# A change to a kernel

A Trainium2 kernel in Tile for eight cores. Each change is traced through the code before it is run; then its result is given, and at the end why.

## The inputs

From the reference program:

~~~python
kernel_name = 'mk_macaron_d1_jaxref_r8_17dc33'
~~~

The reference program's inputs, by name, type and shape, before any split over the cores:

~~~text
L0_attn_x: bfloat16 [8, 512, 128]
L0_attn_W_attn: bfloat16 [384, 128]
L0_attn_W_proj: bfloat16 [128, 128]
L0_attn_lora_attn_A: bfloat16 [128, 64]
L0_attn_lora_attn_B: bfloat16 [64, 384]
L0_attn_lora_proj_A: bfloat16 [128, 64]
L0_attn_lora_proj_B: bfloat16 [64, 128]
L0_attn_bn_gamma: bfloat16 [384]
L0_attn_bn_beta: bfloat16 [384]
L0_ffn_gate_w: bfloat16 [32, 128]
L0_ffn_gate_up_w: bfloat16 [32, 128, 128]
L0_ffn_down_w: bfloat16 [32, 128, 64]
~~~

## The kernel

This version passes the check below.

~~~python
import concourse.bass as bass
import concourse.tile as tile
from concourse import mybir
from concourse.masks import make_identity
F32 = mybir.dt.float32
BF16 = mybir.dt.bfloat16
ALU = mybir.AluOpType
ACT = mybir.ActivationFunctionType
AX = mybir.AxisListType
PSUM = bass.MemoryType.PSUM
EPS = 1e-5
NEG = -1.0e30
P = 128
def input_shard_spec():
    eight = ("core_a", "core_b", "hbm")
    return {"L0_attn_x": (eight, None, None),
            "L0_ffn_gate_up_w": (None, eight, None),
            "L0_ffn_down_w": (None, None, eight)}
def kernel(tc, ins, outs):
    nc = tc.nc
    x_in = ins["L0_attn_x"]
    out = outs[0]
    groups = [list(range(8))]
    from contextlib import ExitStack
    with ExitStack() as st:
        cst = st.enter_context(tc.sbuf_pool(name="cst", bufs=1))
        wk = st.enter_context(tc.sbuf_pool(name="wk", bufs=1))
        rot = st.enter_context(tc.sbuf_pool(name="rot", bufs=8))
        pg = st.enter_context(tc.tile_pool(name="pg", bufs=2, space=PSUM))
        pu = st.enter_context(tc.tile_pool(name="pu", bufs=2, space=PSUM))
        py = st.enter_context(tc.tile_pool(name="py", bufs=2, space=PSUM))
        pm = st.enter_context(tc.tile_pool(name="pm", bufs=2, space=PSUM))
        x_sb = cst.tile([P, 2, 2, 128], BF16, name="x_sb")
        nc.sync.dma_start(out=x_sb[:].rearrange("p h i c -> p h (i c)"),
                          in_=x_in[0].rearrange("(h p i) c -> p h (i c)", h=2, i=2))
        wgu = cst.tile([P, 2, 2, 128], BF16, name="wgu")
        gu_d = ins["L0_ffn_gate_up_w"]
        for t in range(2):
            nc.sync.dma_start(out=wgu[:, t].rearrange("p b h -> p (b h)"),
                              in_=gu_d[:, t * 8:(t + 1) * 8, :].rearrange("e (k b) h -> e k (b h)", k=4))
        gate_sb = cst.tile([32, 128], BF16, name="gate_sb")
        nc.sync.dma_start(out=gate_sb[:], in_=ins["L0_ffn_gate_w"][:, :])
        dwn = cst.tile([P, 32, 8], BF16, name="dwn")
        with nc.allow_non_contiguous_dma("short rows"):
            nc.sync.dma_start(out=dwn[:], in_=ins["L0_ffn_down_w"].rearrange("e h d -> h e d"))
        wat = cst.tile([P, 3, 128], BF16, name="wat")
        la = cst.tile([P, 64], BF16, name="la")
        lb = cst.tile([64, 384], BF16, name="lb")
        wpr = cst.tile([P, 128], BF16, name="wpr")
        pa = cst.tile([P, 64], BF16, name="pa")
        pb = cst.tile([64, 128], BF16, name="pb")
        gam = cst.tile([P, 3], BF16, name="gam")
        bet = cst.tile([P, 3], BF16, name="bet")
        def load_attn():
            nc.sync.dma_start(out=wat[:], in_=ins["L0_attn_W_attn"].rearrange("(i j) c -> i j c", j=3))
            nc.sync.dma_start(out=la[:], in_=ins["L0_attn_lora_attn_A"][:, :])
            nc.sync.dma_start(out=lb[:], in_=ins["L0_attn_lora_attn_B"][:, :])
            nc.sync.dma_start(out=wpr[:], in_=ins["L0_attn_W_proj"][:, :])
            nc.sync.dma_start(out=pa[:], in_=ins["L0_attn_lora_proj_A"][:, :])
            nc.sync.dma_start(out=pb[:], in_=ins["L0_attn_lora_proj_B"][:, :])
            with nc.allow_non_contiguous_dma("gamma/beta"):
                nc.sync.dma_start(out=gam[:], in_=ins["L0_attn_bn_gamma"].rearrange("(g p) -> p g", p=P))
                nc.sync.dma_start(out=bet[:], in_=ins["L0_attn_bn_beta"].rearrange("(g p) -> p g", p=P))
        nc.scalar.preload_act_table_set("natural_log_exp_and_others")
        ident = cst.tile([P, 128], BF16, name="ident")
        make_identity(nc, ident[:])
        cmat = cst.tile([P, 128], BF16, name="cmat")
        nc.gpsimd.tensor_scalar_add(cmat[:], ident[:], -1.0 / 128)
        epsb = cst.tile([P, 1], F32, name="epsb")
        nc.gpsimd.memset(epsb[:], EPS)
        mhalf = cst.tile([P, 4], F32, name="mhalf")
        nc.gpsimd.memset(mhalf[:], -0.5)
        identf = cst.tile([P, 128], F32, name="identf")
        msk = cst.tile([P, 2, 2, 128], BF16, name="msk")
        def late_consts():
            nc.gpsimd.tensor_copy(identf[:], ident[:])
            nc.gpsimd.memset(msk[:], 0.0)
            for i in range(2):
                for k in range(2):
                    nc.gpsimd.affine_select(out=msk[:, i, k, :], in_=msk[:, i, k, :], pattern=[[-1, 128]],
                                            compare_op=ALU.is_ge, fill=NEG, base=(0 if k <= i else -1),
                                            channel_multiplier=1)
        wT = [cst.tile([P, 8, 2, 128], BF16, name=f"wT{t}") for t in range(2)]
        dT = cst.tile([P, 8, 2, 128], BF16, name="dT")
        myw = [cst.tile([P, 2, 128], BF16, name=f"myw{t}") for t in range(2)]
        myd = cst.tile([P, 2, 128], BF16, name="myd")
        def prep_w(t, copy):
            ps = (pg, pu)[t].tile([P, 2, 128], BF16, tag="gu"[t], name=f"wt{t}")
            for b in range(2):
                nc.tensor.transpose(ps[:, b, :], wgu[:, t, b, :], ident[:])
            copy(myw[t][:], ps[:])
        pd = pg.tile([P, 2, 128], BF16, tag="g")
        def prep_d_pe():
            dwv = dwn[:].rearrange("h e (k b) -> h b (e k)", k=4)
            for b in range(2):
                nc.tensor.transpose(pd[:, b, :], dwv[:, b, :], ident[:])
        def share(cc, sem, dst, src):
            return cc.remote_dma_broadcast_einops(
                dst[:].rearrange("p r b h -> p r (b h)"), src[:].rearrange("p b h -> p (b h)"),
                remote_sem=sem, repeat="R p f -> S p R f")
        def ln_stats(src, n, nm):
            st6 = wk.tile([P, n, 6], F32, name="st6" + nm)
            mv = wk.tile([P, n, 2], F32, name="mv" + nm)
            for i in range(n):
                nc.vector.bn_stats(out=st6[:, i, :], in_=src[i])
            for i in range(n):
                nc.vector.bn_aggr(out=mv[:, i, :], in_=st6[:, i, :])
            return mv
        def ln_rstd(mv, n, nm, on_act):
            rs = wk.tile([P, n], F32, name="rs" + nm)
            nmr = wk.tile([P, n], F32, name="nmr" + nm)
            if on_act:
                lv = wk.tile([P, n], F32, name="lv" + nm)
                nc.scalar.activation(lv[:], mv[:, :, 1], ACT.Ln, bias=epsb[:])
                nc.scalar.activation(rs[:], lv[:], ACT.Exp, scale=-0.5)
            else:
                ve = wk.tile([P, n], F32, name="ve" + nm)
                nc.vector.tensor_scalar_add(ve[:], mv[:, :, 1], EPS)
                nc.gpsimd.tensor_tensor(rs[:], ve[:], mhalf[:, :n], op=ALU.pow)
            nc.vector.scalar_tensor_tensor(nmr[:], mv[:, :, 0], -1.0, rs[:], op0=ALU.mult, op1=ALU.mult)
            return rs, nmr
        def ln_apply(src, mv, rs, nmr, o, zT, nm, engs=("dve", "act")):
            z = wk.tile([P, 2, 128], BF16, name="z" + nm)
            def norm():
                for i in range(2):
                    k = o + i
                    if engs[i] == "act":
                        nc.scalar.activation(z[:, i, :], src[k], ACT.Identity, bias=nmr[:, k:k + 1],
                                             scale=rs[:, k:k + 1])
                    else:
                        eng = nc.vector if engs[i] == "dve" else nc.gpsimd
                        eng.tensor_scalar(z[:, i, :], src[k], mv[:, k, 0:1], rs[:, k:k + 1],
                                          op0=ALU.subtract, op1=ALU.mult)
            def flip(copy=nc.vector.tensor_copy):
                pz = pm.tile([P, 2, 128], BF16, tag="m")
                for i in range(2):
                    nc.tensor.transpose(pz[:, i, :], z[:, i, :], ident[:])
                copy(zT, pz[:].rearrange("p i t -> p (i t)"))
            return norm, flip
        gateT = cst.tile([P, 32], BF16, name="gateT")
        gateC = cst.tile([P, 2, 32], BF16, name="gateC")
        def router(n, nm, zTs, gT, use_exp, rs=None):
            r = {}
            def logits():
                r["pl"] = pl = pm.tile([P, n, 32], F32, tag="m", name="pl" + nm)
                for i in range(n):
                    for k, g in enumerate(gT):
                        nc.tensor.matmul(pl[:, i, :], zTs[i // 2][:, (i % 2) * 128:(i % 2 + 1) * 128], g,
                                         start=(k == 0), stop=(k == len(gT) - 1))
            def top8():
                pl = r["pl"]
                m8 = wk.tile([P, n, 8], F32, name="m8" + nm)
                r["rep"] = rep = wk.tile([P, n, 32], F32, name="rep" + nm)
                r["lg"] = lg = wk.tile([P, n, 32], F32, name="lg" + nm)
                for i in range(n):
                    nc.vector.max(out=m8[:, i, :], in_=pl[:, i, :])
                nc.vector.tensor_tensor(lg[:], pl[:], m8[:, :, 0:1].to_broadcast([P, n, 32]), op=ALU.subtract)
                if rs is not None:
                    nc.vector.tensor_tensor(lg[:], lg[:], rs[:].unsqueeze(2).to_broadcast([P, n, 32]),
                                            op=ALU.mult)
                for i in range(n):
                    nc.vector.match_replace(out=rep[:, i, :], in_to_replace=m8[:, i, :],
                                            in_values=pl[:, i, :], imm_value=NEG)
            def act():
                r["ex"] = ex = wk.tile([P, n, 32], F32, name="ex" + nm)
                if use_exp:
                    r["ins"] = nc.scalar.activation(ex[:], r["lg"][:], ACT.Exp)
                else:
                    r["th"] = th = wk.tile([P, n, 32], F32, name="th" + nm)
                    r["ins"] = nc.scalar.activation(th[:], r["lg"][:], ACT.Tanh, scale=0.5)
            def weights1():
                ex = r["ex"]
                if not use_exp:
                    th = r["th"]
                    dn = wk.tile([P, n, 32], F32, name="dn" + nm)
                    nc.vector.tensor_scalar(dn[:], th[:], -1.0, 1.0, op0=ALU.mult, op1=ALU.add)
                    nc.vector.reciprocal(dn[:], dn[:])
                    nc.vector.scalar_tensor_tensor(ex[:], th[:], 1.0, dn[:], op0=ALU.add, op1=ALU.mult)
            def weights2():
                ex = r["ex"]
                nc.vector.scalar_tensor_tensor(ex[:], r["rep"][:], 0.1 * NEG, ex[:], op0=ALU.is_lt, op1=ALU.mult)
                r["sm"] = sm = wk.tile([P, n], F32, name="sm" + nm)
                nc.vector.tensor_reduce(out=sm[:], in_=ex[:], axis=AX.X, op=ALU.add)
                nc.vector.reciprocal(sm[:], sm[:])
            def weights3():
                cb = wk.tile([P, n, 32], BF16, name="cb" + nm)
                nc.vector.scalar_tensor_tensor(cb[:], r["ex"][:], 0.5,
                                               r["sm"][:].unsqueeze(2).to_broadcast([P, n, 32]),
                                               op0=ALU.mult, op1=ALU.mult)
                r["cbx"] = cbx = wk.tile([P, n, 32, 4], BF16, name="cbx" + nm)
                nc.vector.tensor_copy(cbx[:], cb[:].unsqueeze(3).to_broadcast([P, n, 32, 4]))
            def spread():
                pw = pm.tile([P, n, 128], BF16, tag="m", name="pw" + nm)
                r["wbs"] = []
                for i in range(n):
                    nc.tensor.transpose(pw[:, i, :], r["cbx"][:, i].rearrange("p e k -> p (e k)"), ident[:])
                for hh in range(n // 2):
                    wbc = wk.tile([P, 256], BF16, name=f"wbc{nm}{hh}")
                    nc.vector.tensor_copy(wbc[:], pw[:, 2 * hh:2 * hh + 2, :].rearrange("p i t -> p (i t)"))
                    r["wbs"].append(wbc)
            return r, [logits, top8, act, weights1, weights2, weights3, spread]
        def ffn_front(jj, zT, act_u):
            g = pg.tile([P, 2, 256], F32, tag="g")
            u = pu.tile([P, 2, 256], F32, tag="u")
            for b in range(2):
                nc.tensor.matmul(g[:, b, :], wT[jj % 2][:, jj // 2, b, :], zT, start=True, stop=True)
            for b in range(2):
                nc.tensor.matmul(u[:, b, :], wT[jj % 2][:, 4 + jj // 2, b, :], zT, start=True, stop=True)
            s = rot.tile([P, 2, 256], BF16, tag="s")
            last = nc.scalar.activation(s[:], g[:], ACT.Silu)
            t = rot.tile([P, 2, 256], BF16, tag="t")
            if act_u:
                ub = rot.tile([P, 2, 256], BF16, tag="ub")
                nc.scalar.copy(ub[:], u[:])
                nc.vector.tensor_tensor(t[:], s[:], ub[:], op=ALU.mult)
            else:
                nc.vector.tensor_tensor(t[:], s[:], u[:], op=ALU.mult)
            return t, last
        def ffn_h(t, wbc, pool_h):
            h = rot.tile([P, 2, 256], BF16, tag="h")
            eng = nc.gpsimd if pool_h else nc.vector
            eng.tensor_tensor(h[:], t[:], wbc[:].unsqueeze(1).to_broadcast([P, 2, 256]), op=ALU.mult)
            return h
        def ffn_y(jj, h, y, started):
            for b in range(2):
                for i in range(2):
                    nc.tensor.matmul(y[:, i, :], h[:, b, i * 128:(i + 1) * 128], dT[:, jj, b, :],
                                     start=(not started and jj == 0 and b == 0 and i == 0),
                                     stop=(jj == 7 and b == 1), skip_group_check=True)
        LAG_H = 1
        ORDERED = {mybir.EngineType.PE, mybir.EngineType.DVE, mybir.EngineType.Activation}
        ALL4 = ORDERED | {mybir.EngineType.Pool}
        def ffn_stream(zTs, wbs, y, started, hooks, pool_h, act_u, lag):
            ts, hs = [], {}
            last = None
            for n in range(20):
                if n < 16:
                    t, last = ffn_front(n % 8, zTs[n // 8], n in act_u)
                    ts.append(t)
                m = n - LAG_H
                if 0 <= m < 16 and m not in pool_h:
                    hs[m] = ffn_h(ts[m], wbs()[m // 8], False)
                for f in hooks.get(n, ()):
                    f()
                if m in pool_h:
                    hs[m] = ffn_h(ts[m], wbs()[m // 8], True)
                for m in range(16):
                    if m + lag[m] == n:
                        ffn_y(m % 8, hs[m], y[m // 8], started)
            return last
        x_t = [x_sb[:, 0, 0, :], x_sb[:, 0, 1, :], x_sb[:, 1, 0, :], x_sb[:, 1, 1, :]]
        xT = wk.tile([P, 512], BF16, name="xT")
        zTa = [wk.tile([P, 256], BF16, name=f"zTa{h}") for h in range(2)]
        ys = [py.tile([P, 2, 128], F32, tag="y", name=f"y1{h}") for h in range(2)]
        warm = pg.tile([P, 128], F32, tag="g", name="warm")
        def busy(n):
            for _ in range(n):
                nc.tensor.matmul(warm[:], ident[:], ident[:], start=True, stop=True)
        order = tc.manual_schedule(engines=ALL4)
        order.__enter__()
        st6 = wk.tile([P, 4, 6], F32, name="st6a")
        mv = wk.tile([P, 4, 2], F32, name="mva")
        busy(3)
        px = pm.tile([P, 4, 128], BF16, tag="m")
        for i in range(4):
            nc.tensor.transpose(px[:, i, :], x_t[i], ident[:])
        prep_w(0, nc.scalar.copy)
        prep_w(1, nc.scalar.copy)
        nc.scalar.copy(xT[:], px[:].rearrange("p i t -> p (i t)"))
        for i in range(4):
            nc.vector.bn_stats(out=st6[:, i, :], in_=x_t[i])
        ps = pm.tile([P, 32], BF16, tag="m")
        nc.tensor.transpose(ps[:], gate_sb[:], ident[:32, :32])
        nc.vector.tensor_copy(gateT[:], ps[:])
        busy(4)
        pc = pu.tile([P, 32], F32, tag="u")
        nc.tensor.matmul(pc[:], cmat[:], gateT[:], start=True, stop=True)
        for i in range(4):
            nc.vector.bn_aggr(out=mv[:, i, :], in_=st6[:, i, :])
        nc.vector.tensor_copy(gateC[:, 0, :], pc[:])
        nc.vector.tensor_tensor(gateC[:, 1, :], pc[:], gateC[:, 0, :], op=ALU.subtract)
        rs, nmr = ln_rstd(mv, 4, "a", True)
        r1, rst = router(4, "a", [xT[:, 0:256], xT[:, 256:512]], [gateC[:, 0, :], gateC[:, 1, :]], True, rs)
        an0, af0 = ln_apply(x_t, mv, rs, nmr, 0, zTa[0][:], "a0")
        an1, af1 = ln_apply(x_t, mv, rs, nmr, 2, zTa[1][:], "a1", ("pool", "pool"))
        an0()
        busy(5)
        rst[0]()
        rst[1]()
        busy(6)
        prep_d_pe()
        af0(nc.scalar.copy)
        nc.scalar.copy(myd[:], pd[:])
        with tc.collective(replica_groups=groups, shared_outs=[wT[0][:], wT[1][:], dT[:]], sems=3) as cc:
            sems = cc.sems
            incs = [share(cc, sems[t], wT[t], myw[t]) for t in range(2)]
            an1()
            incs.append(share(cc, sems[2], dT, myd))
            trigger = cc.last_trigger
            cc.wait_inc(sems[0], incs[0], acquire=[wT[0][:]])
            late_consts()
            cc.wait_inc(sems[1], incs[1], acquire=[wT[1][:]])
            cc.wait_inc(sems[2], incs[2], acquire=[dT[:]])
        with tc.issue_after(trigger.ins):
            load_attn()
        rst[2]()
        ld0 = nc.scalar.preload_act_table_set("silu_and_others")
        for h in range(2):
            nc.tensor.matmul(ys[h][:].rearrange("p i c -> p (i c)"), ident[:],
                             x_sb[:, h].rearrange("p i c -> p (i c)"),
                             start=True, stop=False, skip_group_check=True)
        busy(5)
        rst[3]()
        rst[4]()
        rst[5]()
        sel9 = cst.tile([72, 9], F32, name="sel9")
        sel = cst.tile([72, 6], F32, name="sel")
        def prep_sel():
            nc.vector.tensor_reduce(out=sel9[:], in_=identf[:72, :72].rearrange("p (r s) -> p s r", s=9),
                                    axis=AX.X, op=ALU.add)
            nc.vector.tensor_scalar_mul(sel[:, 0:3], sel9[:, 0:6:2], 0.125)
            nc.vector.tensor_scalar_mul(sel9[:, 6:9], sel9[:, 6:9], 0.125)
            nc.vector.scalar_tensor_tensor(sel[:, 3:6], sel9[:, 1:6:2], 0.125, sel9[:, 6:9],
                                           op0=ALU.mult, op1=ALU.add)
        wm = cst.tile([P, 3, 128], BF16, name="wm")
        wmT = cst.tile([P, 128, 3], BF16, name="wmT")
        wcT = cst.tile([P, 128], BF16, name="wcT")
        wmTf = wmT[:].rearrange("p i j -> p (i j)")
        laT = cst.tile([64, 128], BF16, name="laT")
        paT = cst.tile([64, 128], BF16, name="paT")
        wmpT = cst.tile([P, 128], BF16, name="wmpT")
        def prep_a0():
            ps = pm.tile([64, 2, 128], BF16, tag="m")
            nc.tensor.transpose(ps[:, 0, :], la[:], ident[:])
            nc.tensor.transpose(ps[:, 1, :], pa[:], ident[:])
            nc.scalar.copy(laT[:], ps[:, 0, :])
            nc.scalar.copy(paT[:], ps[:, 1, :])
        def prep_a1():
            ps = pm.tile([P, 384], F32, tag="m")
            nc.tensor.matmul(ps[:], ident[:], wat[:].rearrange("p j c -> p (j c)"), start=True, stop=False)
            nc.tensor.matmul(ps[:], laT[:], lb[:], start=False, stop=True)
            nc.scalar.copy(wm[:].rearrange("p j c -> p (j c)"), ps[:])
        def prep_a2():
            ps = pm.tile([P, 3, 128], BF16, tag="m")
            for j in range(3):
                nc.tensor.transpose(ps[:, j, :], wm[:, j, :], ident[:])
            nc.scalar.copy(wmT[:].rearrange("p i j -> p j i"), ps[:])
        def prep_p1():
            ps = pm.tile([P, 128], F32, tag="m")
            nc.tensor.matmul(ps[:], wpr[:], ident[:], start=True, stop=False)
            nc.tensor.matmul(ps[:], pb[:], paT[:], start=False, stop=True)
            nc.scalar.copy(wmpT[:], ps[:])
        def prep_p2():
            ps = pm.tile([P, 128], F32, tag="m")
            nc.tensor.matmul(ps[:], wpr[:], wmpT[:], start=True, stop=True)
            nc.scalar.copy(wcT[:], ps[:])
        gsc = cst.tile([P, 3], F32, name="gsc")
        betf = cst.tile([P, 3], F32, name="betf")
        vp = wk.tile([P, 4, 130], BF16, name="vp")
        def prep_bn():
            nc.gpsimd.tensor_copy(gsc[:], gam[:])
            nc.gpsimd.tensor_scalar_mul(gsc[:, 1:2], gsc[:, 1:2], float(128 ** -0.5))
            nc.gpsimd.tensor_copy(betf[:], bet[:])
            nc.gpsimd.memset(vp[:, :, 128:129], 1.0)
        xq = wk.tile([P, 512], F32, name="xq")
        xkv = wk.tile([P, 2, 512], BF16, name="xkv")
        bst = wk.tile([P, 3, 2, 6], F32, name="bst")
        zTb = [wk.tile([P, 256], BF16, name=f"zTb{h}") for h in range(2)]
        def project(h, c):
            pool, tag = (((pm, "m"), (pu, "u"), (pu, "u")), ((pg, "g"), (pg, "g"), (pm, "m")))[h][c]
            ps = pool.tile([P, 256], F32, tag=tag, name=f"qkv{h}{c}")
            nc.tensor.matmul(ps[:], wmTf[:, c * 128:(c + 1) * 128], zTb[h][:], start=True, stop=True)
            return ps
        def evacuate(h, c, ps):
            if c == 0:
                nc.scalar.copy(xq[:, h * 256:(h + 1) * 256], ps[:])
            else:
                nc.scalar.copy(xkv[:, c - 1, h * 256:(h + 1) * 256], ps[:])
        def count(h, c, ps):
            nc.vector.bn_stats(out=bst[:, c, h, :], in_=ps[:])
        srcs = [[ys[h][:, i, :] for i in range(2)] for h in range(2)]
        ra = {}
        def ln2a_stats():
            ra["mv"] = ln_stats(srcs[0], 2, "b0")
            ra["rs"] = ln_rstd(ra["mv"], 2, "b0", False)
        def ln2a_norm():
            nc.scalar.preload_act_table_set("natural_log_exp_and_others")
            n, ra["flip"] = ln_apply(srcs[0], ra["mv"], *ra["rs"], 0, zTb[0][:], "b0", ("act", "act"))
            n()
        LAG1 = (5, 5, 5, 5, 5, 4, 3, 3, 5, 5, 4, 4, 4, 4, 3, 3)
        ffn_stream([zTa[0][:], zTa[1][:]], lambda: r1["wbs"], ys, True, {
            0: [af1],
            1: [rst[6]],
            5: [prep_bn],
            6: [prep_a0, prep_sel],
            7: [prep_a1],
            8: [prep_a2],
            13: [ln2a_stats],
            16: [ln2a_norm],
        }, (0, 1, 3, 4, 8, 9, 11), (9, 11, 13), LAG1)
        ra["flip"](nc.scalar.copy)
        mvb = ln_stats(srcs[1], 2, "b1")
        rsb, nmrb = ln_rstd(mvb, 2, "b1", True)
        nb, fb = ln_apply(srcs[1], mvb, rsb, nmrb, 0, zTb[1][:], "b1")
        pa_ = [project(0, c) for c in range(3)]
        nb()
        count(0, 0, pa_[0])
        fb()
        pb_ = [project(1, c) for c in range(2)]
        for c in range(1, 3):
            count(0, c, pa_[c])
        for c in range(3):
            evacuate(0, c, pa_[c])
        pb_.append(project(1, 2))
        for c in range(3):
            count(1, c, pb_[c])
        for c in range(3):
            evacuate(1, c, pb_[c])
        order.__exit__(None, None, None)
        stats = wk.tile([P, 9], F32, name="stats")
        for c in range(3):
            nc.vector.bn_aggr(out=stats[:, 2 * c:2 * c + 2], in_=bst[:, c].rearrange("p h s -> p (h s)"))
        nc.vector.tensor_tensor(stats[:, 6:9], stats[:, 0:6:2], stats[:, 0:6:2], op=ALU.mult)
        pst = pm.tile([9, 128], F32, tag="m")
        nc.tensor.transpose(pst[:], stats[:], identf[:])
        mine = wk.tile([9, 128], F32, name="mine")
        nc.vector.tensor_copy(mine[:], pst[:])
        every = wk.tile([72, 128], F32, name="every")
        with tc.collective(replica_groups=groups, shared_outs=[every[:]], sems=1) as cc:
            (recv,) = cc.sems
            inc = cc.remote_dma_broadcast_einops(every[:], mine[:], remote_sem=recv, repeat="R p f -> S (R p) f")
            cc.wait_inc(recv, inc, acquire=[every[:]])
        prep_p1()
        prep_p2()
        pst = pm.tile([P, 6], F32, tag="m")
        nc.tensor.matmul(pst[:], every[:], sel[:], start=True, stop=True)
        gs = wk.tile([P, 6], F32, name="gs")
        nc.vector.tensor_copy(gs[:], pst[:])
        msq = wk.tile([P, 3], F32, name="msq")
        nc.vector.tensor_tensor(msq[:], gs[:, 0:3], gs[:, 0:3], op=ALU.mult)
        var = wk.tile([P, 3], F32, name="var")
        nc.vector.tensor_tensor(var[:], gs[:, 3:6], msq[:], op=ALU.subtract)
        nc.vector.tensor_scalar_max(var[:], var[:], 0.0)
        rstd = wk.tile([P, 3], F32, name="rstd")
        nc.scalar.activation(var[:], var[:], ACT.Ln, bias=epsb[:])
        nc.scalar.activation(rstd[:], var[:], ACT.Exp, scale=-0.5)
        av = wk.tile([P, 3], F32, name="av")
        nc.vector.tensor_tensor(av[:], rstd[:], gsc[:], op=ALU.mult)
        qa = wk.tile([P, 1], F32, name="qa")
        nc.vector.tensor_tensor(qa[:], av[:, 0:1], av[:, 1:2], op=ALU.mult)
        qb = wk.tile([P, 1], F32, name="qb")
        nc.vector.tensor_tensor(qb[:], betf[:, 0:1], av[:, 1:2], op=ALU.mult)
        qn = wk.tile([P, 1], F32, name="qn")
        nc.vector.scalar_tensor_tensor(qn[:], gs[:, 0:1], qa[:], qb[:], op0=ALU.mult, op1=ALU.subtract)
        qe = wk.tile([P, 512], BF16, name="qe")
        for h in range(2):
            nc.vector.tensor_scalar(qe[:, h * 256:(h + 1) * 256], xq[:, h * 256:(h + 1) * 256],
                                    qa[:], qn[:], op0=ALU.mult, op1=ALU.subtract)
        wca = wk.tile([P, 128], BF16, name="wca")
        nc.vector.tensor_scalar(wca[:], wcT[:], av[:, 2:3], None, op0=ALU.mult)
        pv = pm.tile([P, 4, 128], F32, tag="m")
        for i in range(4):
            nc.tensor.matmul(pv[:, i, :], xkv[:, 1, i * 128:(i + 1) * 128], wca[:], start=True, stop=True)
        for h in range(2):
            nc.scalar.copy(vp[:, 2 * h:2 * h + 2, 0:128], pv[:, 2 * h:2 * h + 2, :])
        x1b = [wk.tile([P, 2, 128], F32, name=f"x1b{h}") for h in range(2)]
        bv = wk.tile([P, 1], F32, name="bv")
        nc.vector.scalar_tensor_tensor(bv[:], gs[:, 2:3], av[:, 2:3], betf[:, 2:3], op0=ALU.mult, op1=ALU.subtract)
        bvb = wk.tile([P, 128], BF16, name="bvb")
        nc.vector.tensor_scalar(bvb[:], bv[:].to_broadcast([P, 128]), -1.0, None, op0=ALU.mult)
        for h in range(2):
            nc.tensor.matmul(ys[h][:], bvb[:], wcT[:].unsqueeze(1).to_broadcast([P, 2, 128]),
                             start=False, stop=True, skip_group_check=True)
            nc.scalar.copy(x1b[h][:], ys[h][:])
        x2 = [wk.tile([P, 2, 128], F32, name=f"x2{h}") for h in range(2)]
        def attn_tile(k):
            h, i = k // 2, k % 2
            n = 256 * (h + 1)
            ss = pg.tile([P, 512], F32, tag="g")
            nc.tensor.matmul(ss[:, :n], qe[:, k * 128:(k + 1) * 128], xkv[:, 0, :n], start=True, stop=False)
            nc.tensor.matmul(ss[:, n - 256:n], ident[:], msk[:, i].rearrange("p k t -> p (k t)"),
                             start=False, stop=True)
            nm = rot.tile([P, 1], F32, tag="nm")
            nc.vector.tensor_reduce(out=nm[:], in_=ss[:, :n], axis=AX.X, op=ALU.max, negate=True)
            p = rot.tile([P, 512], BF16, tag="p")
            e_ins = nc.scalar.activation(p[:, :n], ss[:, :n], ACT.Exp, bias=nm[:])
            pp = pu.tile([P, 512], BF16, tag="u")
            for b in range(n // 128):
                nc.tensor.transpose(pp[:, b * 128:(b + 1) * 128], p[:, b * 128:(b + 1) * 128], ident[:])
            pT = rot.tile([P, 512], BF16, tag="pT")
            nc.vector.tensor_copy(pT[:, :n], pp[:, :n])
            po = pm.tile([P, 130], F32, tag="m")
            for b in range(n // 128):
                nc.tensor.matmul(po[:, :129], pT[:, b * 128:(b + 1) * 128], vp[:, b, :129],
                                 start=(b == 0), stop=(b == n // 128 - 1))
            ri = rot.tile([P, 1], F32, tag="ri")
            nc.vector.reciprocal(ri[:], po[:, 128:129])
            nc.vector.scalar_tensor_tensor(x2[h][:, i, :], po[:, 0:128], ri[:], x1b[h][:, i, :],
                                           op0=ALU.mult, op1=ALU.add)
            return e_ins
        zTc = [wk.tile([P, 256], BF16, name=f"zTc{h}") for h in range(2)]
        def ln3(h):
            src = [x2[h][:, i, :] for i in range(2)]
            mv = ln_stats(src, 2, f"c{h}")
            rs, nmr = ln_rstd(mv, 2, f"c{h}", False)
            for f in ln_apply(src, mv, rs, nmr, 0, zTc[h][:], f"c{h}"):
                f()
        wb2 = [None, None]
        for k in range(4):
            last_exp = attn_tile(k)
            if k == 1:
                ln3(0)
                rc0, stages = router(2, "c0", [zTc[0][:]], [gateT[:]], True)
                for f in stages:
                    f()
                wb2[0] = rc0["wbs"][0]
        ln3(1)
        res = [wk.tile([P, 256], BF16, name=f"res{h}") for h in range(2)]
        allr = [wk.tile([P, 8, 256], BF16, name=f"allr{h}") for h in range(2)]
        rc1, c1 = router(2, "c1", [zTc[1][:]], [gateT[:]], False)
        def c1_last():
            c1[6]()
            wb2[1] = rc1["wbs"][0]
        y2 = [py.tile([P, 2, 128], F32, tag="y", name=f"y2{h}") for h in range(2)]
        def output(h):
            y = y2[h]
            nc.vector.tensor_tensor(res[h][:], x2[h][:].rearrange("p i c -> p (i c)"),
                                    y[:].rearrange("p i c -> p (i c)"), op=ALU.add)
            with tc.collective(replica_groups=groups, shared_outs=[allr[h][:]], sems=1) as cc:
                (recv,) = cc.sems
                inc = cc.remote_dma_broadcast_einops(allr[h][:], res[h][:], remote_sem=recv,
                                                     repeat="R p f -> S p R f")
                cc.wait_inc(recv, inc, acquire=[allr[h][:]])
            nc.sync.dma_start(
                out=out.rearrange("r (h p i) c -> h p r (i c)", h=2, i=2)[h], in_=allr[h][:])
        LAG2 = (5, 5, 5, 5, 5, 4, 4, 3, 5, 5, 4, 5, 4, 4, 3, 3)
        with tc.issue_after(last_exp.ins), tc.issue_after(rc0["ins"].ins):
            with tc.manual_schedule(engines=ORDERED):
                ffn_stream([zTc[0][:], zTc[1][:]], lambda: wb2, y2, False,
                           {0: [c1[0]], 1: [c1[1]], 2: [c1[2]], 3: [c1[3]], 4: [c1[4]], 5: [c1[5]], 7: [c1_last],
                            12: [lambda: output(0)]},
                           (0, 1, 3, 4, 8, 9, 11), (1, 3, 5, 7, 9, 11, 13), LAG2)
        output(1)
~~~

## The check

Each version is built for the chip and then run in the instruction-level simulator with its race detector on. The run must end, and the outputs must be finite and agree with the reference within bounds. A version can fail by a data race, a semaphore race, a deadlock, NaN or inf, wrong values, a read of memory that it has not written, or a refusal by the build. The simulator fills memory that was never written with NaN and refuses most reads of bytes that still belong to an earlier tile. Tile gives a tile its slot at its first write; tiles of one tag take their slots in the order in which the code first writes them, while other ready work may be reordered; a deadlock over slots is found when the kernel is built. The race detector takes semaphore waits and drains, with what follows from them, as order. Queue order serves between TensorE's matmuls and transposes, except in the row-tile case below; on another engine it does not order a compute instruction's write after an earlier compute instruction's read, whatever the distance. It also counts as data races, when nothing orders them, two engines on one PSUM bank and 32-partition quadrant, reads included; two matmuls from different row tiles of one tiling mode into one bank and quadrant; and two Pool instructions in which different Q7 cores both read or both write the same 16 partitions, the cores being counted from each operand's start partition. A wait on an engine's compute instruction covers its earlier compute instructions. Most reads of SBUF or PSUM bytes last written under another tensor's name are refused, padding included.

## Change 1, to the kernel above

~~~diff
--- before.py
+++ after.py
@@ -117,8 +117,11 @@
                 ve = wk.tile([P, n], F32, name="ve" + nm)
                 nc.vector.tensor_scalar_add(ve[:], mv[:, :, 1], EPS)
                 nc.gpsimd.tensor_tensor(rs[:], ve[:], mhalf[:, :n], op=ALU.pow)
+            if on_act:
+                ln_nmr(mv, rs, nmr)
+            return rs, nmr
+        def ln_nmr(mv, rs, nmr):
             nc.vector.scalar_tensor_tensor(nmr[:], mv[:, :, 0], -1.0, rs[:], op0=ALU.mult, op1=ALU.mult)
-            return rs, nmr
         def ln_apply(src, mv, rs, nmr, o, zT, nm, engs=("dve", "act")):
             z = wk.tile([P, 2, 128], BF16, name="z" + nm)
             def norm():
@@ -169,9 +172,8 @@
                     r["th"] = th = wk.tile([P, n, 32], F32, name="th" + nm)
                     r["ins"] = nc.scalar.activation(th[:], r["lg"][:], ACT.Tanh, scale=0.5)
             def weights1():
-                ex = r["ex"]
                 if not use_exp:
-                    th = r["th"]
+                    th, ex = r["th"], r["ex"]
                     dn = wk.tile([P, n, 32], F32, name="dn" + nm)
                     nc.vector.tensor_scalar(dn[:], th[:], -1.0, 1.0, op0=ALU.mult, op1=ALU.add)
                     nc.vector.reciprocal(dn[:], dn[:])
@@ -183,12 +185,10 @@
                 nc.vector.tensor_reduce(out=sm[:], in_=ex[:], axis=AX.X, op=ALU.add)
                 nc.vector.reciprocal(sm[:], sm[:])
             def weights3():
-                cb = wk.tile([P, n, 32], BF16, name="cb" + nm)
-                nc.vector.scalar_tensor_tensor(cb[:], r["ex"][:], 0.5,
-                                               r["sm"][:].unsqueeze(2).to_broadcast([P, n, 32]),
-                                               op0=ALU.mult, op1=ALU.mult)
                 r["cbx"] = cbx = wk.tile([P, n, 32, 4], BF16, name="cbx" + nm)
-                nc.vector.tensor_copy(cbx[:], cb[:].unsqueeze(3).to_broadcast([P, n, 32, 4]))
+                for i in range(n):
+                    nc.vector.tensor_scalar(cbx[:, i], r["ex"][:, i].unsqueeze(2).to_broadcast([P, 32, 4]),
+                                            r["sm"][:, i:i + 1], 0.5, op0=ALU.mult, op1=ALU.mult)
             def spread():
                 pw = pm.tile([P, n, 128], BF16, tag="m", name="pw" + nm)
                 r["wbs"] = []
@@ -310,6 +310,7 @@
                              x_sb[:, h].rearrange("p i c -> p (i c)"),
                              start=True, stop=False, skip_group_check=True)
         busy(5)
+        af1()
         rst[3]()
         rst[4]()
         rst[5]()
@@ -322,46 +323,42 @@
             nc.vector.tensor_scalar_mul(sel9[:, 6:9], sel9[:, 6:9], 0.125)
             nc.vector.scalar_tensor_tensor(sel[:, 3:6], sel9[:, 1:6:2], 0.125, sel9[:, 6:9],
                                            op0=ALU.mult, op1=ALU.add)
-        wm = cst.tile([P, 3, 128], BF16, name="wm")
         wmT = cst.tile([P, 128, 3], BF16, name="wmT")
         wcT = cst.tile([P, 128], BF16, name="wcT")
         wmTf = wmT[:].rearrange("p i j -> p (i j)")
-        laT = cst.tile([64, 128], BF16, name="laT")
-        paT = cst.tile([64, 128], BF16, name="paT")
+        lpT = cst.tile([64, 2, 128], BF16, name="lpT")
         wmpT = cst.tile([P, 128], BF16, name="wmpT")
         def prep_a0():
             ps = pm.tile([64, 2, 128], BF16, tag="m")
             nc.tensor.transpose(ps[:, 0, :], la[:], ident[:])
             nc.tensor.transpose(ps[:, 1, :], pa[:], ident[:])
-            nc.scalar.copy(laT[:], ps[:, 0, :])
-            nc.scalar.copy(paT[:], ps[:, 1, :])
+            nc.scalar.copy(lpT[:], ps[:])
         def prep_a1():
-            ps = pm.tile([P, 384], F32, tag="m")
-            nc.tensor.matmul(ps[:], ident[:], wat[:].rearrange("p j c -> p (j c)"), start=True, stop=False)
-            nc.tensor.matmul(ps[:], laT[:], lb[:], start=False, stop=True)
-            nc.scalar.copy(wm[:].rearrange("p j c -> p (j c)"), ps[:])
-        def prep_a2():
-            ps = pm.tile([P, 3, 128], BF16, tag="m")
+            ps = pm.tile([P, 3, 128], F32, tag="m")
             for j in range(3):
-                nc.tensor.transpose(ps[:, j, :], wm[:, j, :], ident[:])
+                nc.tensor.matmul(ps[:, j, :], wat[:, j, :], ident[:], start=True, stop=False)
+                nc.tensor.matmul(ps[:, j, :], lb[:, j * 128:(j + 1) * 128], lpT[:, 0, :], start=False, stop=True)
             nc.scalar.copy(wmT[:].rearrange("p i j -> p j i"), ps[:])
         def prep_p1():
             ps = pm.tile([P, 128], F32, tag="m")
             nc.tensor.matmul(ps[:], wpr[:], ident[:], start=True, stop=False)
-            nc.tensor.matmul(ps[:], pb[:], paT[:], start=False, stop=True)
+            nc.tensor.matmul(ps[:], pb[:], lpT[:, 1, :], start=False, stop=True)
             nc.scalar.copy(wmpT[:], ps[:])
         def prep_p2():
             ps = pm.tile([P, 128], F32, tag="m")
             nc.tensor.matmul(ps[:], wpr[:], wmpT[:], start=True, stop=True)
             nc.scalar.copy(wcT[:], ps[:])
-        gsc = cst.tile([P, 3], F32, name="gsc")
-        betf = cst.tile([P, 3], F32, name="betf")
-        vp = wk.tile([P, 4, 130], BF16, name="vp")
+        gqk = cst.tile([P, 2], F32, name="gqk")
+        gbv = cst.tile([P, 2], F32, name="gbv")
+        vp = [wk.tile([P, 2, 130], BF16, name=f"vp{h}") for h in range(2)]
         def prep_bn():
-            nc.gpsimd.tensor_copy(gsc[:], gam[:])
-            nc.gpsimd.tensor_scalar_mul(gsc[:, 1:2], gsc[:, 1:2], float(128 ** -0.5))
-            nc.gpsimd.tensor_copy(betf[:], bet[:])
-            nc.gpsimd.memset(vp[:, :, 128:129], 1.0)
+            nc.gpsimd.tensor_tensor(gqk[:, 0:1], gam[:, 0:1], gam[:, 1:2], op=ALU.mult)
+            nc.gpsimd.tensor_tensor(gqk[:, 1:2], bet[:, 0:1], gam[:, 1:2], op=ALU.mult)
+            nc.gpsimd.tensor_scalar_mul(gqk[:], gqk[:], float(128 ** -0.5))
+            nc.gpsimd.tensor_copy(gbv[:, 0:1], gam[:, 2:3])
+            nc.gpsimd.tensor_copy(gbv[:, 1:2], bet[:, 2:3])
+            for h in range(2):
+                nc.gpsimd.memset(vp[h][:, :, 128:129], 1.0)
         xq = wk.tile([P, 512], F32, name="xq")
         xkv = wk.tile([P, 2, 512], BF16, name="xkv")
         bst = wk.tile([P, 3, 2, 6], F32, name="bst")
@@ -385,19 +382,18 @@
             ra["rs"] = ln_rstd(ra["mv"], 2, "b0", False)
         def ln2a_norm():
             nc.scalar.preload_act_table_set("natural_log_exp_and_others")
+            ln_nmr(ra["mv"], *ra["rs"])
             n, ra["flip"] = ln_apply(srcs[0], ra["mv"], *ra["rs"], 0, zTb[0][:], "b0", ("act", "act"))
             n()
         LAG1 = (5, 5, 5, 5, 5, 4, 3, 3, 5, 5, 4, 4, 4, 4, 3, 3)
         ffn_stream([zTa[0][:], zTa[1][:]], lambda: r1["wbs"], ys, True, {
-            0: [af1],
             1: [rst[6]],
-            5: [prep_bn],
-            6: [prep_a0, prep_sel],
-            7: [prep_a1],
-            8: [prep_a2],
+            4: [prep_a0],
+            5: [prep_a1],
+            7: [prep_bn],
             13: [ln2a_stats],
             16: [ln2a_norm],
-        }, (0, 1, 3, 4, 8, 9, 11), (9, 11, 13), LAG1)
+        }, (0, 1, 2, 5, 7, 9, 11), (7, 9, 10, 11, 13), LAG1)
         ra["flip"](nc.scalar.copy)
         mvb = ln_stats(srcs[1], 2, "b1")
         rsb, nmrb = ln_rstd(mvb, 2, "b1", True)
@@ -416,7 +412,6 @@
             count(1, c, pb_[c])
         for c in range(3):
             evacuate(1, c, pb_[c])
-        order.__exit__(None, None, None)
         stats = wk.tile([P, 9], F32, name="stats")
         for c in range(3):
             nc.vector.bn_aggr(out=stats[:, 2 * c:2 * c + 2], in_=bst[:, c].rearrange("p h s -> p (h s)"))
@@ -430,91 +425,141 @@
             (recv,) = cc.sems
             inc = cc.remote_dma_broadcast_einops(every[:], mine[:], remote_sem=recv, repeat="R p f -> S (R p) f")
             cc.wait_inc(recv, inc, acquire=[every[:]])
+        prep_sel()
         prep_p1()
         prep_p2()
+        x1 = [wk.tile([P, 2, 128], F32, name=f"x1{h}") for h in range(2)]
+        for h in range(2):
+            nc.scalar.copy(x1[h][:], ys[h][:])
         pst = pm.tile([P, 6], F32, tag="m")
         nc.tensor.matmul(pst[:], every[:], sel[:], start=True, stop=True)
         gs = wk.tile([P, 6], F32, name="gs")
         nc.vector.tensor_copy(gs[:], pst[:])
         msq = wk.tile([P, 3], F32, name="msq")
         nc.vector.tensor_tensor(msq[:], gs[:, 0:3], gs[:, 0:3], op=ALU.mult)
+        mneg = wk.tile([P, 1], F32, name="mneg")
+        nc.vector.tensor_scalar_mul(mneg[:], gs[:, 0:1], -1.0)
         var = wk.tile([P, 3], F32, name="var")
         nc.vector.tensor_tensor(var[:], gs[:, 3:6], msq[:], op=ALU.subtract)
         nc.vector.tensor_scalar_max(var[:], var[:], 0.0)
         rstd = wk.tile([P, 3], F32, name="rstd")
         nc.scalar.activation(var[:], var[:], ACT.Ln, bias=epsb[:])
         nc.scalar.activation(rstd[:], var[:], ACT.Exp, scale=-0.5)
-        av = wk.tile([P, 3], F32, name="av")
-        nc.vector.tensor_tensor(av[:], rstd[:], gsc[:], op=ALU.mult)
         qa = wk.tile([P, 1], F32, name="qa")
-        nc.vector.tensor_tensor(qa[:], av[:, 0:1], av[:, 1:2], op=ALU.mult)
+        nc.vector.scalar_tensor_tensor(qa[:], rstd[:, 0:1], rstd[:, 1:2], gqk[:, 0:1], op0=ALU.mult, op1=ALU.mult)
+        qt = wk.tile([P, 1], F32, name="qt")
+        nc.vector.tensor_tensor(qt[:], rstd[:, 1:2], gqk[:, 1:2], op=ALU.mult)
         qb = wk.tile([P, 1], F32, name="qb")
-        nc.vector.tensor_tensor(qb[:], betf[:, 0:1], av[:, 1:2], op=ALU.mult)
-        qn = wk.tile([P, 1], F32, name="qn")
-        nc.vector.scalar_tensor_tensor(qn[:], gs[:, 0:1], qa[:], qb[:], op0=ALU.mult, op1=ALU.subtract)
-        qe = wk.tile([P, 512], BF16, name="qe")
-        for h in range(2):
-            nc.vector.tensor_scalar(qe[:, h * 256:(h + 1) * 256], xq[:, h * 256:(h + 1) * 256],
-                                    qa[:], qn[:], op0=ALU.mult, op1=ALU.subtract)
+        nc.vector.scalar_tensor_tensor(qb[:], mneg[:], qa[:], qt[:], op0=ALU.mult, op1=ALU.add)
+        qe = [wk.tile([P, 256], BF16, name=f"qe{h}") for h in range(2)]
+        nc.vector.tensor_scalar(qe[0][:], xq[:, 0:256], qa[:], qb[:], op0=ALU.mult, op1=ALU.add)
+        nc.scalar.activation(qe[1][:], xq[:, 256:512], ACT.Identity, bias=qb[:], scale=qa[:])
+        av = wk.tile([P, 1], F32, name="av")
+        nc.gpsimd.tensor_tensor(av[:], rstd[:, 2:3], gbv[:, 0:1], op=ALU.mult)
         wca = wk.tile([P, 128], BF16, name="wca")
-        nc.vector.tensor_scalar(wca[:], wcT[:], av[:, 2:3], None, op0=ALU.mult)
+        nc.gpsimd.tensor_scalar(wca[:], wcT[:], av[:], None, op0=ALU.mult)
+        bv = wk.tile([P, 1], F32, name="bv")
+        nc.gpsimd.tensor_scalar(bv[:], gs[:, 2:3], av[:], gbv[:, 1:2], op0=ALU.mult, op1=ALU.subtract)
+        bvb = wk.tile([P, 128], BF16, name="bvb")
+        nc.gpsimd.tensor_scalar(bvb[:], bv[:].to_broadcast([P, 128]), -1.0, None, op0=ALU.mult)
+        x2 = [wk.tile([P, 2, 128], F32, name=f"x2{h}") for h in range(2)]
+        at = [{} for _ in range(4)]
+        spool = ((pg, "g"), (pg, "g"), (pu, "u"), (pu, "u"))
+        def a_scores(k):
+            h, i = k // 2, k % 2
+            n = 256 * (h + 1)
+            pool, tag = spool[k]
+            at[k]["ss"] = ss = pool.tile([P, 512], F32, tag=tag, name=f"ss{k}")
+            nc.tensor.matmul(ss[:, :n], qe[h][:, i * 128:(i + 1) * 128], xkv[:, 0, :n], start=True, stop=False)
+            nc.tensor.matmul(ss[:, n - 256:n], ident[:], msk[:, i].rearrange("p k t -> p (k t)"),
+                             start=False, stop=True)
+        def a_max(k):
+            n = 256 * (k // 2 + 1)
+            at[k]["nm"] = nm = wk.tile([P, 1], F32, name=f"nm{k}")
+            nc.vector.tensor_reduce(out=nm[:], in_=at[k]["ss"][:, :n], axis=AX.X, op=ALU.max, negate=True)
+        def a_exp(k):
+            n = 256 * (k // 2 + 1)
+            at[k]["p"] = p = wk.tile([P, 512], BF16, name=f"p{k}")
+            nc.scalar.activation(p[:, :n], at[k]["ss"][:, :n], ACT.Exp, bias=at[k]["nm"][:])
+        def a_flip(k):
+            n = 256 * (k // 2 + 1)
+            pool, tag = spool[k]
+            at[k]["pp"] = pp = pool.tile([P, 512], BF16, tag=tag, name=f"pp{k}")
+            for b in range(n // 128):
+                nc.tensor.transpose(pp[:, b * 128:(b + 1) * 128], at[k]["p"][:, b * 128:(b + 1) * 128], ident[:])
+        def a_copy(k, copy):
+            n = 256 * (k // 2 + 1)
+            at[k]["pT"] = pT = wk.tile([P, 512], BF16, name=f"pT{k}")
+            copy(pT[:, :n], at[k]["pp"][:, :n])
+        def a_out(k):
+            n = 256 * (k // 2 + 1)
+            at[k]["po"] = po = pm.tile([P, 130], F32, tag="m", name=f"po{k}")
+            for b in range(n // 128):
+                nc.tensor.matmul(po[:, :129], at[k]["pT"][:, b * 128:(b + 1) * 128], vp[b // 2][:, b % 2, :129],
+                                 start=(b == 0), stop=(b == n // 128 - 1))
+        def a_norm(k):
+            po = at[k]["po"]
+            ri = wk.tile([P, 1], F32, name=f"ri{k}")
+            nc.vector.reciprocal(ri[:], po[:, 128:129])
+            nc.vector.scalar_tensor_tensor(x2[k // 2][:, k % 2, :], po[:, 0:128], ri[:], x1[k // 2][:, k % 2, :],
+                                           op0=ALU.mult, op1=ALU.add)
+        vcopy = nc.vector.tensor_copy
+        a_scores(0)
+        a_scores(1)
+        a_max(0)
+        a_max(1)
         pv = pm.tile([P, 4, 128], F32, tag="m")
         for i in range(4):
-            nc.tensor.matmul(pv[:, i, :], xkv[:, 1, i * 128:(i + 1) * 128], wca[:], start=True, stop=True)
-        for h in range(2):
-            nc.scalar.copy(vp[:, 2 * h:2 * h + 2, 0:128], pv[:, 2 * h:2 * h + 2, :])
-        x1b = [wk.tile([P, 2, 128], F32, name=f"x1b{h}") for h in range(2)]
-        bv = wk.tile([P, 1], F32, name="bv")
-        nc.vector.scalar_tensor_tensor(bv[:], gs[:, 2:3], av[:, 2:3], betf[:, 2:3], op0=ALU.mult, op1=ALU.subtract)
-        bvb = wk.tile([P, 128], BF16, name="bvb")
-        nc.vector.tensor_scalar(bvb[:], bv[:].to_broadcast([P, 128]), -1.0, None, op0=ALU.mult)
-        for h in range(2):
-            nc.tensor.matmul(ys[h][:], bvb[:], wcT[:].unsqueeze(1).to_broadcast([P, 2, 128]),
-                             start=False, stop=True, skip_group_check=True)
-            nc.scalar.copy(x1b[h][:], ys[h][:])
-        x2 = [wk.tile([P, 2, 128], F32, name=f"x2{h}") for h in range(2)]
-        def attn_tile(k):
-            h, i = k // 2, k % 2
-            n = 256 * (h + 1)
-            ss = pg.tile([P, 512], F32, tag="g")
-            nc.tensor.matmul(ss[:, :n], qe[:, k * 128:(k + 1) * 128], xkv[:, 0, :n], start=True, stop=False)
-            nc.tensor.matmul(ss[:, n - 256:n], ident[:], msk[:, i].rearrange("p k t -> p (k t)"),
-                             start=False, stop=True)
-            nm = rot.tile([P, 1], F32, tag="nm")
-            nc.vector.tensor_reduce(out=nm[:], in_=ss[:, :n], axis=AX.X, op=ALU.max, negate=True)
-            p = rot.tile([P, 512], BF16, tag="p")
-            e_ins = nc.scalar.activation(p[:, :n], ss[:, :n], ACT.Exp, bias=nm[:])
-            pp = pu.tile([P, 512], BF16, tag="u")
-            for b in range(n // 128):
-                nc.tensor.transpose(pp[:, b * 128:(b + 1) * 128], p[:, b * 128:(b + 1) * 128], ident[:])
-            pT = rot.tile([P, 512], BF16, tag="pT")
-            nc.vector.tensor_copy(pT[:, :n], pp[:, :n])
-            po = pm.tile([P, 130], F32, tag="m")
-            for b in range(n // 128):
-                nc.tensor.matmul(po[:, :129], pT[:, b * 128:(b + 1) * 128], vp[:, b, :129],
-                                 start=(b == 0), stop=(b == n // 128 - 1))
-            ri = rot.tile([P, 1], F32, tag="ri")
-            nc.vector.reciprocal(ri[:], po[:, 128:129])
-            nc.vector.scalar_tensor_tensor(x2[h][:, i, :], po[:, 0:128], ri[:], x1b[h][:, i, :],
-                                           op0=ALU.mult, op1=ALU.add)
-            return e_ins
+            nc.tensor.matmul(pv[:, i, :], xkv[:, 1, i * 128:(i + 1) * 128], wca[:], start=True, stop=False)
+            nc.tensor.matmul(pv[:, i, :], bvb[:], wcT[:], start=False, stop=True)
+        a_exp(0)
+        a_scores(2)
+        a_max(2)
+        a_exp(1)
+        a_flip(0)
+        a_copy(0, vcopy)
+        nc.scalar.copy(vp[0][:, :, 0:128], pv[:, 0:2, :])
+        a_flip(1)
+        a_scores(3)
+        a_copy(1, vcopy)
+        nc.scalar.copy(vp[1][:, :, 0:128], pv[:, 2:4, :])
+        a_exp(2)
+        a_out(0)
+        a_out(1)
+        a_norm(0)
+        a_max(3)
+        a_exp(3)
+        a_norm(1)
+        a_flip(2)
+        a_flip(3)
         zTc = [wk.tile([P, 256], BF16, name=f"zTc{h}") for h in range(2)]
-        def ln3(h):
-            src = [x2[h][:, i, :] for i in range(2)]
-            mv = ln_stats(src, 2, f"c{h}")
-            rs, nmr = ln_rstd(mv, 2, f"c{h}", False)
-            for f in ln_apply(src, mv, rs, nmr, 0, zTc[h][:], f"c{h}"):
-                f()
+        src2 = [[x2[h][:, i, :] for i in range(2)] for h in range(2)]
+        mvc = ln_stats(src2[0], 2, "c0")
+        rsc, nmrc = ln_rstd(mvc, 2, "c0", True)
+        nc.scalar.preload_act_table_set("silu_and_others")
+        a_copy(2, vcopy)
+        nf, ff = ln_apply(src2[0], mvc, rsc, nmrc, 0, zTc[0][:], "c0", ("dve", "dve"))
+        nf()
+        a_out(2)
+        ff()
+        a_copy(3, vcopy)
+        a_out(3)
+        a_norm(2)
+        rc0, c0 = router(2, "c0", [zTc[0][:]], [gateT[:]], False)
+        c0[0]()
+        c0[1]()
+        c0[2]()
+        rb = {}
+        def ln3b_stats():
+            rb["mv"] = ln_stats(src2[1], 2, "c1")
+            rb["rs"] = ln_rstd(rb["mv"], 2, "c1", False)
+        def ln3b_norm():
+            n, rb["flip"] = ln_apply(src2[1], rb["mv"], *rb["rs"], 0, zTc[1][:], "c1", ("dve", "dve"))
+            n()
         wb2 = [None, None]
-        for k in range(4):
-            last_exp = attn_tile(k)
-            if k == 1:
-                ln3(0)
-                rc0, stages = router(2, "c0", [zTc[0][:]], [gateT[:]], True)
-                for f in stages:
-                    f()
-                wb2[0] = rc0["wbs"][0]
-        ln3(1)
+        def c0_last():
+            c0[6]()
+            wb2[0] = rc0["wbs"][0]
         res = [wk.tile([P, 256], BF16, name=f"res{h}") for h in range(2)]
         allr = [wk.tile([P, 8, 256], BF16, name=f"allr{h}") for h in range(2)]
         rc1, c1 = router(2, "c1", [zTc[1][:]], [gateT[:]], False)
@@ -534,10 +579,16 @@
             nc.sync.dma_start(
                 out=out.rearrange("r (h p i) c -> h p r (i c)", h=2, i=2)[h], in_=allr[h][:])
         LAG2 = (5, 5, 5, 5, 5, 4, 4, 3, 5, 5, 4, 5, 4, 4, 3, 3)
-        with tc.issue_after(last_exp.ins), tc.issue_after(rc0["ins"].ins):
-            with tc.manual_schedule(engines=ORDERED):
-                ffn_stream([zTc[0][:], zTc[1][:]], lambda: wb2, y2, False,
-                           {0: [c1[0]], 1: [c1[1]], 2: [c1[2]], 3: [c1[3]], 4: [c1[4]], 5: [c1[5]], 7: [c1_last],
-                            12: [lambda: output(0)]},
-                           (0, 1, 3, 4, 8, 9, 11), (1, 3, 5, 7, 9, 11, 13), LAG2)
+        ffn_stream([zTc[0][:], zTc[1][:]], lambda: wb2, y2, False, {
+            0: [lambda: a_norm(3), c0[3], c0[4], c0[5]],
+            1: [c0_last],
+            2: [ln3b_stats],
+            3: [ln3b_norm],
+            4: [lambda: rb["flip"](nc.scalar.copy), c1[0], c1[1]],
+            5: [c1[2], c1[3]],
+            6: [c1[4], c1[5]],
+            7: [c1_last],
+            12: [lambda: output(0)],
+        }, (0, 1, 3, 4, 6, 8, 9, 11), (1, 2, 3, 5, 6, 7, 9, 11, 13), LAG2)
+        order.__exit__(None, None, None)
         output(1)
~~~

### Trace

1. Hunks in order.
 - `ln_rstd` writes `nmr` only when `on_act`, through a new `ln_nmr`; otherwise it leaves that write to the caller.
 - `weights1` reads `ex` only in the tanh branch. `weights3` writes `cbx` by one `tensor_scalar` per tile; `cb` goes.
 - `af1()` moves before `rst[3]`; it takes a `pm` "m" slot.
 - `wm`, `laT`, `paT` and `prep_a2` go; `lpT` comes; `prep_a1` forms the transposed weight in one PSUM bank.
 - `gsc`/`betf` become `gqk`/`gbv`; `vp` splits in two.
 - Stream 1 hooks, `pool_h` and `act_u` change; `ln2a_norm` calls `ln_nmr`.
 - `order.__exit__` moves to the end, so PE, DVE, ACT and Pool keep code order through attention and stream 2.
 - The batch-norm fold is rewritten; the V bias moves from `ys` into `pv`; attention becomes `a_*` pieces on tags g, u, m; router c0 uses tanh; stream 2 hooks change.

2. Is any `nmr` read without a write? Calls with `on_act` True ("a", "b1", "c0") reach `ln_nmr(mv, rs, nmr)`. For "b0", `ln2a_norm` runs `ln_nmr(ra["mv"], *ra["rs"])` before its ACT normalisation reads `nmr`. For "c1", `ln_apply` gets `("dve", "dve")`, and that branch reads only `mv` and `rs`. The c1 `nmr` tile is neither written nor read, so no NaN arises from it.

3. `weights3`: output `cbx[:, i]` is [P,32,4]; input is `ex[:, i]` broadcast to the same shape; the scalars are `sm[:, i:i+1]` F32 and 0.5. The product ex·(1/sum)·0.5 equals the old one. With `use_exp`, `weights1` emits nothing, and `weights2` fetches `ex` itself.

4. Does `prep_a1` lose sums to `start=True` clearing a whole bank? `ps` is 3·128·4 = 1536 bytes, one bank. Trip j=0 opens with `wat[:, 0, :]` against `ident` and closes with `lb[:, 0:128]` against `lpT[:, 0, :]`. Only then does j=1 clear the bits. The Trainium skill's PSUM page says that such a matmul clears bits, not data, so the finished columns stay; the same holds through j=2. Value: ps[c,j,i] = wat[i,j,c] + Σ lb[r,jc]·la[i,r], what `wmT` held before after the flip. The K=64 matmul starts on row 0, like the K=128 ones, and is not another row tile of one mode.

5. `lpT` is written whole by `nc.scalar.copy(lpT[:], ps[:])`, both [64,2,128]; half 0 is `la`, half 1 is `pa`, matching `prep_a1` and `prep_p1`. `prep_a0` (n=4) precedes `prep_a1` (n=5).

6. Batch-norm algebra. `gqk[:,0]` = γ0γ1s and `gqk[:,1]` = β0γ1s. `qa` = r0·r1·γ0γ1s, as before. `qb` = −m·qa + r1β0γ1s; the old code subtracted `qn` = m·qa − β0r1γ1s, so the result is identical. `av` = r2γ2. `bv` = m2·av − β2, then `bvb` negates it. Every Pool operand here is in SBUF, as the no-PSUM rule requires, and starts at partition 0, so each Q7 core meets only its own partitions.

7. Does moving the bias into `pv` change values? Each `pv[:, i, :]` now holds v + b. Column 128 of `vp` is 1, so the division gives Σp(v+b)/Σp = attention + b. Previously b was added to x1. These are equal. `pv` is 2048 bytes, one bank, and each i finishes its pair before the next start. `x1` copies `ys` after stream 1.

8. Stream 1. Pool h for m=0 is at n=1 after hook `rst[6]`, so `wbs` exists; m=1 and 2 follow at n=2 and 3. The first DVE h is m=3 at n=4. Smallest lag is 3 and h is made at lag 1, so every `hs[m]` exists. The m slots run af1 `pz`, `pw`, a0, a1; each previous holder is copied out by an instruction emitted earlier. af1 waits for Pool's `an1`, which stands before the collective's waits.

9. With four engines in order, can the attention block form a slot cycle?
 - g: ss0, ss1, pp0, pp1. pp0 wants ss0 free, after `a_max(0)` and `a_exp(0)`, both earlier; pp1 wants `a_exp(1)`, earlier.
 - u: ss2, ss3, pp2, pp3. pp2 wants `a_exp(2)`, pp3 wants `a_exp(3)`, both earlier.
 - m: pv, po0, po1, po2, pz, po3, pl. po1 wants the two `vp` copies, or pst6's `gs` copy if that slot remains; po2 wants `a_norm(0)`; pz wants `a_norm(1)`. All are earlier.
 - po3 is written before `a_norm(2)` is coded. But pz's DVE copy in `ff()` is already emitted and frees a slot. Even `a_norm(2)` depends only on `a_out(2)` and earlier DVE work, not on `a_out(3)`. The following `pl` follows `a_norm(2)`.

10. Data cycles there. PE: scores0, scores1, pv, scores2, flip0, flip1, scores3, out0, out1, flip2, flip3, out2, ff, out3. DVE: max0–2, copy0, copy1, norm0, max3, norm1, LN c0, copy2, nf, ff copy, copy3, norm2. flip3 needs exp3, which needs max3, which follows norm0, which needs out0, earlier on PE. LN c0 needs ACT's Ln/Exp after exp3, whose inputs precede on DVE. copy3 follows the ff copy, whose transposes precede out3. No edge points back.

11. Stream 2. `a_norm(3)` at n=0 frees po3 before `pw` at n=1. `wb2[0]` is set at hook 1, before Pool h[0]. `rb["flip"]` at n=4 has z from n=3, whose statistics at n=2 read x2[1] after `a_norm(3)`. `zTc[1]` is first used at n=8; `wb2[1]` is set at n=7 and first used at n=9.

12. Pool order with `output(0)` at n=12: it may hold Pool until peers' `res[0]` arrives, and h[11] comes after it. Does `res[0]` anywhere need h[11]? y2[0] takes m=0..7, finished at n=5,6,7,8,9,9,10,10. Every core thus broadcasts without h[11]; only time is lost. The `every` collective likewise sends before waiting.

13. Exp sets: `a_exp(3)` and c0's Ln/Exp precede `preload_act_table_set("silu_and_others")`; c0 then uses Tanh, as c1 does under that set. Inputs are ≤ 0, so 1 − tanh stays at least 1.

14. Weighing: the riskiest new access is po3's slot under ordered queues, closed by pz's copy in `ff()` and by `a_norm(2)` not needing `a_out(3)`. Next is `output(0)` on an ordered Pool queue, closed by y2[0] ending at n=10. The builder's treatment of the untouched c1 `nmr` tile is not shown. The forecast is a pass.

Verdict before the run: it passes the check (chance of passing: 83 in 100).

### Result

The version passed the check.

## Why change 1 passed

A near version deadlocked:

~~~text
concourse.bass_interp.DeadlockException: Deadlock detected!
Tile plc0_849 (needed by I-850, InstMatmult from kernel.py::151) is waiting for a slot of tag 'm' of pool 'pm' (bufs=2); all of that tag's slots are held by po2_833, po3_844.
If the tiles on a line above must be live at the same time, raise bufs= for their tag or give some of them another tag.
Core 0, ins I-851, InstMatmult from kernel.py::151 deadlocked waiting for instruction I-850, InstMatmult from kernel.py::151 to start in instruction I-851
Core 0, ins I-855, InstMax from kernel.py::159 deadlocked waiting for instruction I-851, InstMatmult from kernel.py::151 to complete in instruction I-855
[cut]
~~~

From that version to this one:

~~~diff
--- before.py
+++ after.py
@@ -177,5 +177,6 @@
                     dn = wk.tile([P, n, 32], F32, name="dn" + nm)
                     nc.vector.tensor_scalar(dn[:], th[:], -1.0, 1.0, op0=ALU.mult, op1=ALU.add)
-                    nc.vector.scalar_tensor_tensor(ex[:], th[:], 1.0, dn[:], op0=ALU.add, op1=ALU.divide)
+                    nc.vector.reciprocal(dn[:], dn[:])
+                    nc.vector.scalar_tensor_tensor(ex[:], th[:], 1.0, dn[:], op0=ALU.add, op1=ALU.mult)
             def weights2():
                 ex = r["ex"]
@@ -544,4 +545,5 @@
         a_copy(3, vcopy)
         a_out(3)
+        a_norm(2)
         rc0, c0 = router(2, "c0", [zTc[0][:]], [gateT[:]], False)
         c0[0]()
@@ -579,6 +581,6 @@
         LAG2 = (5, 5, 5, 5, 5, 4, 4, 3, 5, 5, 4, 5, 4, 4, 3, 3)
         ffn_stream([zTc[0][:], zTc[1][:]], lambda: wb2, y2, False, {
-            0: [c0[3], c0[4], c0[5]],
-            1: [c0_last, lambda: a_norm(2), lambda: a_norm(3)],
+            0: [lambda: a_norm(3), c0[3], c0[4], c0[5]],
+            1: [c0_last],
             2: [ln3b_stats],
             3: [ln3b_norm],
~~~

The riskiest place is tag "m" of `pm`, with `bufs=2`, once `order.__exit__` moves to the end and PE, DVE, ACT and Pool keep code order. Around router c0 that tag is first written in the order po2, the flip's `pz`, po3, plc0. When `c0[0]()` writes plc0, `pz` is already copied out by `ff()`, so po2 and po3 hold both slots. Only the last read of po2 or of po3 can free one, and those reads are in `a_norm(2)` and `a_norm(3)`.

Here `a_norm(2)` stands right after `a_out(3)` and before `c0[0]()`, so its DVE reads of po2 depend only on earlier work.

In the near version `a_norm(2)` and `a_norm(3)` stood in hook 1 of stream 2, behind `c0[1]` on DVE. The message says plc0_849 waits for a slot held by po2_833, po3_844, and that InstMax I-855 waits for matmul I-851. `top8`'s max waited for the logits, the logits for the slot of po2 or po3, and either release for an `a_norm` queued after that max. The deciding rule is Tile's: a slot is freed only after its tile's last access. The message shows who held the slots, and the code shows where the last accesses stand.

`a_norm(3)` at n=0 likewise precedes `pw` at n=1. The near diff's reciprocal edit does not bear on the slots.

The trace in hindsight. Step 9 decided it: its list of "m" slots finds `a_norm(2)` emitted before `pl`, and step 11 finds `a_norm(3)` before `pw`. Its closing for po1, "the two `vp` copies, or pst6's `gs` copy", holds by the two `vp` copies, which are emitted earlier; pst6's slot does not remain, since pv and po0 are first written before po1 and `bufs=2`.

In step 12, "h[11] comes after it" stands: `LAG_H` is 1, and Pool h[11] is made at n=12 after the hooks. y2[0]'s steps, 5 to 10, recount correctly from `LAG2`.

One sentence of step 11 is false: "`zTc[1]` is first used at n=8". The logits matmuls of `c1[0]` already read it in hook 4. No harm follows, because `rb["flip"]` writes it earlier in that same hook; n=8 is only its first use by `ffn_front`.

Step 12's doubt over Pool is settled further: `cc.wait_inc` by default executes nothing and holds no engine. The untouched c1 `nmr` tile raised no refusal. Nothing on the chip is settled.

To carry over. When a change puts engines in code order across a region, list each PSUM tag's first writes in order and check that the last read of the tile whose slot is needed is emitted before any instruction that waits on the new tile.
